# Reordered the float32r hi/lo split work around the first expert matmuls and the second half of the context transposes on TensorE, ScalarE and VectorE

A Trainium2 kernel in raw Bass, reviewed for correctness before it was run.

## The reference

~~~python
import numpy as np
import jax
import jax.numpy as jnp
def _softmax(x, axis=-1):
    return jax.nn.softmax(x, axis=axis)
def _gelu(x):
    return jax.nn.gelu(x, approximate=True)
def _silu(x):
    return jax.nn.silu(x)
def _sigmoid(x):
    return jax.nn.sigmoid(x)
def _layernorm(x, axis=-1, eps=1e-05):
    m = jnp.mean(x, axis=axis, keepdims=True)
    v = jnp.var(x, axis=axis, keepdims=True)
    return (x - m) / jnp.sqrt(v + eps)
def _scatter_add(tgt, idx, src, axis=0):
    return tgt.at[idx].add(src)
def _segment_sum(src, seg, n):
    return jax.ops.segment_sum(src, seg, n)
kernel_name = 'mk_xattn_ffn_d1_seqx_r8_5ab14e'
def setup_inputs(seed: int=0):
    np.random.seed(seed)
    _w = jnp.asarray
    def _rec_inputs():
        import jax
        import jax.numpy as jnp
        _rk = jax.random.key(seed)
        x = -0.000125 + 0.9999 * jax.random.normal(jax.random.fold_in(_rk, 1), (4, 256, 256), jnp.float32)
        _lenS = 256 - jax.random.randint(jax.random.fold_in(_rk, 7), (4,), 0, max(1, 256 // 4) + 1, jnp.int32)
        _lenS2 = 256 - jax.random.randint(jax.random.fold_in(_rk, 8), (4,), 0, max(1, 256 // 4) + 1, jnp.int32)
        itok_BxS_13_99985 = jax.random.randint(jax.random.fold_in(_rk, 11), (4, 256), 13, 99986, jnp.int32)
        _ctx_2048P = jax.random.normal(jax.random.fold_in(_rk, 12), (4, 16, 256), jnp.float32)
        _ctx_2048c = jax.random.dirichlet(jax.random.fold_in(_rk, 512), 0.3 * jnp.ones((16,), jnp.float32), (4, 256))
        _ctx_2048t = jnp.einsum('bsk,bkd->bsd', _ctx_2048c, _ctx_2048P)
        _ctx_2048t = _ctx_2048t * jax.lax.rsqrt(jnp.mean(jnp.square(_ctx_2048t)) + 1e-12) * 0.953939
        ctx_2048 = 6.82029e-06 + 0.0200006 * (_ctx_2048t + 0.3 * jax.random.normal(jax.random.fold_in(_rk, 612), (4, 256, 256), jnp.float32))
        return (x, itok_BxS_13_99985, ctx_2048)
    x, itok_BxS_13_99985, ctx_2048 = _rec_inputs()
    def _L0_xattn_setup():
        import jax, jax.numpy as jnp
        import numpy as np
        B, S, D = (4, 512, 256)
        E = 4
        F = 1024 // E
        VOCAB = 12500
        key = jax.random.key(seed)
        k1, k2, k3, k4, k5 = jax.random.split(key, 5)
        hidden_states = jax.random.normal(k1, (B, S, D), dtype=jnp.float32)
        token_ids = jax.random.randint(k2, (B, S), 0, VOCAB, dtype=jnp.int64)
        Wg = jax.random.normal(k3, (E, F, D), dtype=jnp.float32) * 0.02
        Wu = jax.random.normal(k4, (E, F, D), dtype=jnp.float32) * 0.02
        Wd = jax.random.normal(k5, (E, D, F), dtype=jnp.float32) * 0.02
        return {'hidden_states': hidden_states, 'token_ids': token_ids, 'Wg': Wg, 'Wu': Wu, 'Wd': Wd}
    _L0_xattn_all = _L0_xattn_setup()
    _L0_xattn_in = {k: v for k, v in _L0_xattn_all.items() if k in ()}
    del _L0_xattn_all
    def _L0_ffn_setup():
        import jax, jax.numpy as jnp
        import numpy as np
        BLOCK_SIZE = 32
        HIDDEN_SIZE = 256
        MLP_DIM = 2048
        NVFP4_LUT = jnp.array([0.0, 0.5, 1.0, 1.5, 2.0, 3.0, 4.0, 6.0, 0.0, -0.5, -1.0, -1.5, -2.0, -3.0, -4.0, -6.0], dtype=jnp.float32)
        def dequant_nvfp4(W_packed, scales, block=BLOCK_SIZE):
            N = W_packed.shape[0]
            low = W_packed & 15
            high = W_packed >> 4 & 15
            idx = jnp.stack([low, high], axis=-1).reshape(N, -1)
            vals = NVFP4_LUT[idx]
            K = vals.shape[1]
            vals = vals.reshape(N, K // block, block) * scales[:, :, None]
            return vals.reshape(N, K)
        key = jax.random.key(seed)
        ks = jax.random.split(key, 7)
        x = jax.random.normal(ks[0], (4, 32, HIDDEN_SIZE), dtype=jnp.float32)
        gate_W_packed = jax.random.randint(ks[1], (MLP_DIM, HIDDEN_SIZE // 2), 0, 32, dtype=jnp.int32)
        gate_scales = jax.random.uniform(ks[2], (MLP_DIM, HIDDEN_SIZE // BLOCK_SIZE), dtype=jnp.float32) * 0.1 + 0.001
        up_W_packed = jax.random.randint(ks[3], (MLP_DIM, HIDDEN_SIZE // 2), 0, 32, dtype=jnp.int32)
        up_scales = jax.random.uniform(ks[4], (MLP_DIM, HIDDEN_SIZE // BLOCK_SIZE), dtype=jnp.float32) * 0.1 + 0.001
        down_W_packed = jax.random.randint(ks[5], (HIDDEN_SIZE, MLP_DIM // 2), 0, 32, dtype=jnp.int32)
        down_scales = jax.random.uniform(ks[6], (HIDDEN_SIZE, MLP_DIM // BLOCK_SIZE), dtype=jnp.float32) * 0.1 + 0.001
        return {'x': x, 'gate_W_packed': gate_W_packed, 'gate_scales': gate_scales, 'up_W_packed': up_W_packed, 'up_scales': up_scales, 'down_W_packed': down_W_packed, 'down_scales': down_scales}
    _L0_ffn_all = _L0_ffn_setup()
    _L0_ffn_in = {k: v for k, v in _L0_ffn_all.items() if k in ('gate_W_packed', 'gate_scales', 'up_W_packed', 'up_scales', 'down_W_packed', 'down_scales')}
    del _L0_ffn_all
    return {'x': x, 'itok_BxS_13_99985': itok_BxS_13_99985, 'ctx_2048': ctx_2048, 'L0_ffn_gate_W_packed': _L0_ffn_in['gate_W_packed'], 'L0_ffn_gate_scales': _L0_ffn_in['gate_scales'], 'L0_ffn_up_W_packed': _L0_ffn_in['up_W_packed'], 'L0_ffn_up_scales': _L0_ffn_in['up_scales'], 'L0_ffn_down_W_packed': _L0_ffn_in['down_W_packed'], 'L0_ffn_down_scales': _L0_ffn_in['down_scales']}
def reference(x, itok_BxS_13_99985, ctx_2048, L0_ffn_gate_W_packed, L0_ffn_gate_scales, L0_ffn_up_W_packed, L0_ffn_up_scales, L0_ffn_down_W_packed, L0_ffn_down_scales):
    import jax
    import jax.numpy as jnp
    def _L0_xattn_ref(hidden_states, token_ids, Wg, Wu, Wd):
        import jax, jax.numpy as jnp
        import numpy as np
        B, S, D = (4, 512, 256)
        E = 4
        F = 1024 // E
        VOCAB = 12500
        tokens_per_expert = VOCAB // E
        tid = jnp.clip(token_ids, 0, VOCAB - 1)
        expert_ids = jnp.minimum(tid // tokens_per_expert, E - 1)
        out = jnp.zeros_like(hidden_states)
        for e in range(E):
            g = jax.nn.silu(jnp.einsum('bsd,fd->bsf', hidden_states, Wg[e]))
            u = jnp.einsum('bsd,fd->bsf', hidden_states, Wu[e])
            y = jnp.einsum('bsf,df->bsd', g * u, Wd[e])
            out = jnp.where((expert_ids == e)[..., None], y, out)
        return out
    def _L0_ffn_ref(x, gate_W_packed, gate_scales, up_W_packed, up_scales, down_W_packed, down_scales):
        import jax, jax.numpy as jnp
        import numpy as np
        BLOCK_SIZE = 32
        HIDDEN_SIZE = 256
        MLP_DIM = 2048
        NVFP4_LUT = jnp.array([0.0, 0.5, 1.0, 1.5, 2.0, 3.0, 4.0, 6.0, 0.0, -0.5, -1.0, -1.5, -2.0, -3.0, -4.0, -6.0], dtype=jnp.float32)
        def dequant_nvfp4(W_packed, scales, block=BLOCK_SIZE):
            N = W_packed.shape[0]
            low = W_packed & 15
            high = W_packed >> 4 & 15
            idx = jnp.stack([low, high], axis=-1).reshape(N, -1)
            vals = NVFP4_LUT[idx]
            K = vals.shape[1]
            vals = vals.reshape(N, K // block, block) * scales[:, :, None]
            return vals.reshape(N, K)
        B, S, H = x.shape
        xt = x.reshape(B * S, H)
        Wg = dequant_nvfp4(gate_W_packed, gate_scales)
        Wu = dequant_nvfp4(up_W_packed, up_scales)
        Wd = dequant_nvfp4(down_W_packed, down_scales)
        gate = jnp.einsum('th,nh->tn', xt, Wg)
        up = jnp.einsum('th,nh->tn', xt, Wu)
        gelu = jnp.tanh(0.7978845608028654 * (gate + 0.044715 * gate ** 3)) * gate * 0.5 + gate * 0.5
        inter = gelu * up
        out = jnp.einsum('tn,hn->th', inter, Wd)
        return out.reshape(B, S, H)
    x = x + _L0_xattn_ref(_layernorm(x, axis=-1), itok_BxS_13_99985, ctx_2048, ctx_2048, ctx_2048)
    x = x + _L0_ffn_ref(_layernorm(x, axis=-1), L0_ffn_gate_W_packed, L0_ffn_gate_scales, L0_ffn_up_W_packed, L0_ffn_up_scales, L0_ffn_down_W_packed, L0_ffn_down_scales)
    return x
_drawn_inputs = setup_inputs
def setup_inputs(seed=0):
    import zlib
    import numpy as np
    out = dict(_drawn_inputs(seed))
    spreads = {}
    factors = {}
    for name, (base, spread) in spreads.items():
        noise = np.random.default_rng([zlib.crc32(name.encode()), seed]).standard_normal(out[name].shape)
        drawn = base * np.exp(spread * noise) if base else spread * noise
        out[name] = jnp.asarray(drawn.astype(out[name].dtype))
    for name, factor in factors.items():
        out[name] = (out[name] * factor).astype(out[name].dtype)
    return out
~~~

## The kernel before

This version passed the check below.

~~~python
import concourse.bass as bass
from concourse import mybir
from contextlib import ExitStack
P = 128
TOKENS, D = 1024, 256
TT = TOKENS // P
KT = D // P
CHUNK = 512
CT = CHUNK // P
E = 4
EF = E * 256
QI = E * KT
EI = 2 * QI
PER_EXPERT = 12500 // E
EPS = 1e-5
WARM_UP = 10
N = 2048
NT = N // P
NPAIR = NT // 2
BLOCK = 32
FP4_SHIFT = 64.0
EARLY = 2
LATE = NPAIR - EARLY
H_AT = {6: 2, 7: 3, 15: 4, 16: 5}
W_AT = {8: 0, 9: 1, 12: 2, 13: 3}
STATS_AT = {1: (1, 0), 2: (1, 1), 10: (2, 0), 11: (2, 1)}
NORM_AT = {3: (1, 0), 4: (1, 1), 12: (2, 0), 13: (2, 1)}
MASK_AT = {4: 4, 5: 5, 6: 6, 7: 7}
DECODE_AT = {5: 0, 9: 1}
def xattn_ffn(nc, x, tok, ctx_w, gate_w, gate_s, up_w, up_s, down_w, down_s, out):
    fp32, f32r, bf16 = mybir.dt.float32, mybir.dt.float32r, mybir.dt.bfloat16
    i32, u16, fp8 = mybir.dt.int32, mybir.dt.uint16, mybir.dt.float8e4
    ALU, ACT = mybir.AluOpType, mybir.ActivationFunctionType
    ds = bass.ds
    stack = ExitStack()
    with stack:
        def sb(name, shape, dt):
            return stack.enter_context(nc.sbuf_tensor(name, shape, dt))
        def sem(name):
            return stack.enter_context(nc.semaphore(name))
        x_sb = sb("x_sb", [P, TT, D], fp32)
        ident = sb("ident", [P, P], fp32)
        neg_half = sb("neg_half", [P, TT], fp32)
        warm = sb("warm", [1, 2], fp32)
        stats = sb("stats", [P, TT, 6], fp32)
        mean_var = sb("mean_var", [P, TT, 2], fp32)
        var = sb("var", [P, TT], fp32)
        rstd = sb("rstd", [P, TT], fp32)
        ctx_sb = sb("ctx_sb", [P, TT * D], fp32)
        def all_masks(words):
            return words.bitcast(bf16).rearrange("p (j e t) -> p j e t", j=CT, e=E)
        d_pk = sb("d_pk", [P, KT * N // 2], i32)
        words = CT * E * P // 2
        small = d_pk[0:TT, words:]
        below = small[:, 0:2 * P].bitcast(fp32).rearrange("j (k t) -> j k t", k=2)
        mask_row = small[:, 2 * P:4 * P].bitcast(bf16).rearrange("j (e t) -> j e t", e=E)
        pick = small[:, 4 * P:8 * P].bitcast(bf16).rearrange("k (j t) -> k j t", j=TT)
        mask = (all_masks(d_pk[:, 0:words]), all_masks(ctx_sb[:, 0:words]))
        outT_sb = ctx_sb[:, 0:KT * CHUNK].rearrange("p (h t) -> p h t", h=KT)
        h_sb = sb("h_sb", [P, CT, D], fp32)
        cT_hi = sb("cT_hi", [P, KT, EF], f32r)
        cT_lo = sb("cT_lo", [P, KT, EF], f32r)
        hT_hi = sb("hT_hi", [P, KT, TOKENS], f32r)
        hT_lo = sb("hT_lo", [P, KT, TOKENS], f32r)
        act_sb = sb("act_sb", [P, 2, CHUNK], fp32)
        zeros = act_sb[:, 0, 0:CHUNK // 2].bitcast(bf16)
        prod_sb = [sb("prod0", [P, CHUNK], fp32), sb("prod1", [P, CHUNK], fp32), None]
        prod_hi = sb("prod_hi", [P, 3, CHUNK], f32r)
        prod_lo = sb("prod_lo", [P, 3, CHUNK], f32r)
        gu_pk = sb("gu_pk", [P, 2, NT * 128], i32)
        gu_sc = sb("gu_sc", [P, 2, NPAIR, 16], fp32)
        d_sc = sb("d_sc", [P, KT * N // BLOCK], fp32)
        d_scx = sb("d_scx", [P, KT, 128], fp32)
        code_hi = sb("code_hi", [P, 512], u16)
        code_lh = sb("code_lh", [P, 512], u16)
        code_mag = sb("code_mag", [P, 512], u16)
        code_sgn = sb("code_sgn", [P, 512], u16)
        gu_code = sb("gu_code", [P, 512], u16)
        d_code = sb("d_code", [P, 256], u16)
        gu_nat = sb("gu_nat", [P, 2, 2, D], fp32)
        tok_sb = gu_nat[0:TT, 0, 0, 0:P].bitcast(i32)
        d_nat = sb("d_nat", [P, KT, 2, P], fp32)
        prod_sb[2] = d_nat[:, :, :, :].rearrange("p h i n -> p (h i n)")
        wgu_hi = sb("wgu_hi", [P, 2, KT, N], f32r)
        wgu_lo = sb("wgu_lo", [P, 2, KT, N], f32r)
        wd_hi = sb("wd_hi", [P, NT * D], f32r)
        wd_lo = sb("wd_lo", [P, NT * D], f32r)
        bank = [stack.enter_context(nc.psum_tensor(f"bank{b}", [P, 512], fp32)) for b in range(8)]
        ps_z = bank[0:2]
        ps_y = (bank[4:6], bank[2:4])
        ps_gate, ps_up, ps_o = (bank[0], bank[2]), (bank[1], bank[3]), bank[4:6]
        ps_h, ps_w = bank[6], bank[7]
        ps_mask = bank[4:6] + bank[2:4] + bank[2:4] * 2
        ps_out = (bank[6], bank[7])
        s_tok = sem("s_tok")
        s_x, s_ctx = [sem("s_x0"), sem("s_x1"), sem("s_x2")], [sem("s_ctx0"), sem("s_ctx1")]
        s_gusc, s_dsc = sem("s_gusc"), sem("s_dsc")
        s_gupk, s_dpk = [sem("s_gupk0"), sem("s_gupk1")], sem("s_dpk")
        s_out = [sem(f"s_out{n}") for n in range(4)]
        warm_ok = sem("warm_ok")
        pick_ok, ident_ok, pow_ok = sem("pick_ok"), sem("ident_ok"), sem("pow_ok")
        scales_ok = sem("scales_ok")
        mask_step, mask_rows = sem("mask_step"), sem("mask_rows")
        mask_ps, mask_ok = sem("mask_ps"), sem("mask_ok")
        ln_step = sem("ln_step")
        var_ready = sem("var_ready")
        rstd_ready = sem("rstd_ready")
        cT_ps, cT_hi_ok, cT_lo_ok = sem("cT_ps"), sem("cT_hi_ok"), sem("cT_lo_ok")
        h_ready = sem("h_ready")
        h_ps, h_hi_ok, h_lo_ok = sem("h_ps"), sem("h_hi_ok"), sem("h_lo_ok")
        z_ready = sem("z_ready")
        silu_ready = sem("silu_ready")
        a_ready = sem("a_ready")
        am_ready = sem("am_ready")
        a_hi_ok, a_lo_ok = sem("a_hi_ok"), sem("a_lo_ok")
        y_done = sem("y_done")
        x1_ready = sem("x1_ready")
        gu_step, d_step = sem("gu_step"), sem("d_step")
        gu_codes, d_codes = sem("gu_codes"), sem("d_codes")
        gu_nat_ok, d_nat_ok = sem("gu_nat_ok"), sem("d_nat_ok")
        w_ps, w_hi_ok, w_lo_ok = sem("w_ps"), sem("w_hi_ok"), sem("w_lo_ok")
        gate_ready, up_ready = sem("gate_ready"), sem("up_ready")
        gelu_ready = sem("gelu_ready")
        inter_ready = sem("inter_ready")
        i_hi_ok, i_lo_ok = sem("i_hi_ok"), sem("i_lo_ok")
        o_ready = sem("o_ready")
        outT_ok = sem("outT_ok")
        out_ps = sem("out_ps")
        res_ready = sem("res_ready")
        def piece_gu_late(t, m):
            return 2 * EARLY + 3 * t + 1 + m
        def piece_d_early(t):
            return 2 * EARLY + 3 * t
        def piece_d_late(t):
            return 2 * EARLY + 2 * LATE + t
        def piece_d(t):
            return piece_d_early(t) if t < LATE else piece_d_late(t)
        def h_bank(piece):
            return ps_w if piece in (1, 3) else ps_h
        def gu_bank(m, piece):
            return ps_h if m == 1 and piece >= 2 * EARLY else ps_w
        def finished(batch, half):
            t0 = CT * (batch % 2)
            return slice(2 * half, 2 * half + 2) if batch == 0 else slice(t0, t0 + CT)
        x_v = x.rearrange("(j p) d -> p j d", p=P)
        out_v = out.rearrange("(j p) d -> p j d", p=P)
        chunk_cols = [slice(c * CHUNK, (c + 1) * CHUNK) for c in range(2)]
        block = stack.enter_context(nc.Block())
        @block.sync
        def _(sp):
            ctx_v = ctx_w.rearrange("(b p) c -> p b c", p=P)
            ctx_blocks = ctx_sb[:, :].rearrange("p (b c) -> p b c", b=TT)
            for half in range(2):
                tiles = slice(2 * half, 2 * half + 2)
                sp.dma_start(x_sb[:, tiles, :], x_v[:, tiles, :]).then_inc(s_x[half], 16)
            sp.dma_start(tok_sb[:, :], tok.rearrange("(j p) -> j p", p=P)).then_inc(s_tok, 16)
            for half in range(2):
                blocks = slice(CT * half, CT * half + CT)
                sp.dma_start(ctx_blocks[:, blocks, :], ctx_v[:, blocks, :]).then_inc(s_ctx[half], 16)
            sp.dma_start(x_sb[:, CT:TT, :], x_v[:, CT:TT, :]).then_inc(s_x[2], 16)
            for m, s in enumerate((gate_s, up_s)):
                sp.dma_start(gu_sc[:, m, :, :],
                             s.rearrange("(p g i) b -> p g (i b)", g=NPAIR, i=2)).then_inc(s_gusc, 16)
            sp.dma_start(d_sc[:, :].rearrange("p (h b) -> p h b", h=KT),
                         down_s.rearrange("(h p) b -> p h b", p=P)).then_inc(s_dsc, 16)
            for part in range(2):
                cols = slice(part * N // 2, (part + 1) * N // 2)
                for m, w in enumerate((gate_w, up_w)):
                    sp.dma_start(gu_pk[:, m, cols],
                                 w.rearrange("(p i) c -> p (i c)", i=NT)[:, cols]).then_inc(s_gupk[part], 16)
            sp.wait_ge(mask_ok, TT)
            sp.wait_ge(am_ready, QI)
            sp.dma_start(d_pk[:, :].rearrange("p (h c) -> p h c", h=KT),
                         down_w.rearrange("(h p) c -> p h c", p=P)).then_inc(s_dpk, 16)
            for n in range(4):
                sp.wait_ge(res_ready, n + 1)
                sp.dma_start(out_v[:, 2 * n:2 * n + 2, :], x_sb[:, 2 * n:2 * n + 2, :]).then_inc(s_out[n], 16)
            for n in range(4):
                sp.wait_ge(s_out[n], 16)
        @block.gpsimd
        def _(pool):
            nc.gpsimd.memset(zeros[:, :], 0.0).then_inc(warm_ok, 1)
            nc.gpsimd.memset(pick[:, :, :], 0.0).then_inc(pick_ok, 1)
            nc.gpsimd.memset(ident[:, :], 0.0).then_inc(ident_ok, 1)
            nc.gpsimd.memset(neg_half[:, :], -0.5).then_inc(pow_ok, 1)
            pool.wait_ge(pick_ok, 1)
            nc.gpsimd.affine_select(out=pick[:, :, :], in_=pick[:, :, :], compare_op=ALU.not_equal, fill=1.0,
                                    base=0, pattern=[[-1, TT], [0, P]], channel_multiplier=1).then_inc(pick_ok, 1)
            pool.wait_ge(ident_ok, 1)
            nc.gpsimd.affine_select(out=ident[:, :], in_=ident[:, :], compare_op=ALU.not_equal, fill=1.0,
                                    base=0, pattern=[[-1, P]], channel_multiplier=1).then_inc(ident_ok, 1)
            pool.wait_ge(pow_ok, 1)
            def inv_std(batch, half=1):
                pool.wait_ge(var_ready, half + 1 if batch == 0 else batch + 2)
                t = finished(batch, half)
                nc.gpsimd.tensor_tensor(rstd[:, t], var[:, t], neg_half[:, t], ALU.pow).then_inc(rstd_ready, 1)
            def masked(n):
                c, e = n // QI, n % QI // KT
                pool.wait_ge(a_ready, n + 1)
                if n % QI == 0:
                    pool.wait_ge(mask_ok, CT * (c + 1))
                item = prod_sb[n % 3][:, :].rearrange("p (j t) -> p j t", j=CT)
                nc.gpsimd.tensor_tensor(item, item, mask[c][:, :, e, :],
                                        ALU.mult).then_inc(am_ready, 1)
            def dequant_gu(g):
                pool.wait_ge(gu_codes, g + 1)
                for m in range(2):
                    nc.gpsimd.tensor_tensor(
                        gu_nat[:, m, :, :].rearrange("p i (b c) -> p (i b) c", c=BLOCK),
                        gu_code[:, 256 * m:256 * (m + 1)].bitcast(fp8).rearrange("p (b c) -> p b c", c=BLOCK),
                        gu_sc[:, m, g, :].unsqueeze(2).to_broadcast([P, 16, BLOCK]),
                        ALU.mult).then_inc(gu_nat_ok, 1)
            def dequant_d(g):
                pool.wait_ge(d_codes, g + 1)
                nc.gpsimd.tensor_tensor(
                    d_nat[:, :, :, :].rearrange("p h i q -> p h q i"),
                    d_code[:, :].bitcast(fp8).rearrange("p (h q i) -> p h q i", h=KT, i=2),
                    d_scx[:, :, :].unsqueeze(3).to_broadcast([P, KT, P, 2]),
                    ALU.mult).then_inc(d_nat_ok, 1)
            def lo_inter(n, u):
                pool.wait_ge(i_hi_ok, n + 1)
                nc.gpsimd.tensor_tensor(prod_lo[:, 1 - u, :], prod_sb[1 - u][:, :], prod_hi[:, 1 - u, :].bitcast(fp32),
                                        ALU.subtract).then_inc(i_lo_ok, 1)
            inv_std(0, 0)
            inv_std(0, 1)
            masked(0)
            masked(1)
            masked(2)
            inv_std(1)
            pool.wait_ge(s_gusc, 32)
            nc.gpsimd.tensor_scalar(gu_sc[:, :, :, :].rearrange("p m g b -> p (m g b)"),
                                    gu_sc[:, :, :, :].rearrange("p m g b -> p (m g b)"),
                                    FP4_SHIFT, 1.0, ALU.mult, ALU.mult).then_inc(scales_ok, 1)
            pool.wait_ge(s_dsc, 16)
            nc.gpsimd.tensor_scalar(d_scx[:, :, :].rearrange("p h (b s) -> p (h b) s", s=2),
                                    d_sc[:, :].unsqueeze(2).to_broadcast([P, KT * N // BLOCK, 2]),
                                    FP4_SHIFT, 1.0, ALU.mult, ALU.mult).then_inc(scales_ok, 1)
            pool.wait_ge(scales_ok, 2)
            for n in range(3, EI):
                masked(n)
                if n in DECODE_AT:
                    dequant_gu(DECODE_AT[n])
                if n == 11:
                    inv_std(2)
            dequant_d(0)
            for t in range(NPAIR):
                if t < LATE:
                    dequant_gu(t + EARLY)
                lo_inter(2 * t, 0)
                if t + 1 < NPAIR:
                    dequant_d(t + 1)
                lo_inter(2 * t + 1, 1)
                if t == 1:
                    inv_std(3)
            with pool.Fori(NPAIR, 2 * NPAIR) as t:
                for u in range(2):
                    lo_inter(2 * t + u, u)
        def products(psum, terms, first=True, last=True):
            n = 0
            for w_hi, w_lo, m_hi, m_lo in terms:
                for w, m in ((w_hi, m_hi), (w_hi, m_lo), (w_lo, m_hi)):
                    mm = nc.tensor.matmul(psum, w, m, start=first and n == 0,
                                          stop=last and n == 3 * len(terms) - 1, skip_group_check=True)
                    n += 1
            return mm
        @block.tensor
        def _(pe):
            def spread_mask(j):
                if j >= CT:
                    pe.wait_ge(mask_ok, j - 1)
                nc.tensor.matmul(ps_mask[j][:, :], pick[:, j, :], mask_row[:, :, :],
                                 start=True, stop=True).then_inc(mask_ps, 1)
            def transpose_h(piece, psum, taken=None):
                pe.wait_ge(h_ready, CT * (piece // 2 + 1))
                if taken is not None:
                    pe.wait_ge(h_lo_ok, taken)
                for j in range(CT):
                    mm = nc.tensor.transpose(psum[:, j * P:(j + 1) * P],
                                             h_sb[:, j, piece % 2 * P:(piece % 2 + 1) * P], ident[:, :])
                mm.then_inc(h_ps, 1)
            def transpose_gu(g, m, piece):
                psum = gu_bank(m, piece)
                if piece:
                    pe.wait_ge(w_lo_ok, piece - 1 if psum is ps_h else piece)
                pe.wait_ge(gu_nat_ok, 2 * g + m + 1)
                for kt in range(KT):
                    for i in range(2):
                        c = (2 * kt + i) * P
                        mm = nc.tensor.transpose(psum[:, c:c + P], gu_nat[:, m, i, kt * P:(kt + 1) * P],
                                                 ident[:, :])
                mm.then_inc(w_ps, 1)
            def transpose_d(g, piece):
                pe.wait_ge(w_lo_ok, piece - 1 if g and g <= LATE else piece)
                pe.wait_ge(d_nat_ok, g + 1)
                for i in range(2):
                    for hb in range(KT):
                        c = (2 * i + hb) * P
                        mm = nc.tensor.transpose(ps_w[:, c:c + P], d_nat[:, hb, i, :], ident[:, :])
                mm.then_inc(w_ps, 1)
            def expert_in(n):
                c, q = n // QI, n % QI
                if n >= 2:
                    pe.wait_ge(a_ready, n - 1)
                for kt in range(KT):
                    if n == QI:
                        pe.wait_ge(h_lo_ok, KT + kt + 1)
                    mm = products(ps_z[n % 2][:, :],
                                  [(cT_hi[:, kt, q * P:(q + 1) * P], cT_lo[:, kt, q * P:(q + 1) * P],
                                    hT_hi[:, kt, chunk_cols[c]], hT_lo[:, kt, chunk_cols[c]])],
                                  first=kt == 0, last=kt == KT - 1)
                mm.then_inc(z_ready, 1)
            def first_expert_in():
                def part(w, m, kt, start=False, stop=False):
                    return nc.tensor.matmul(ps_z[0][:, :], w[:, kt, 0:P], m[:, kt, chunk_cols[0]],
                                            start=start, stop=stop)
                pe.wait_ge(cT_lo_ok, 1)
                pe.wait_ge(h_hi_ok, 1)
                part(cT_hi, hT_hi, 0, start=True)
                part(cT_lo, hT_hi, 0)
                pe.wait_ge(h_hi_ok, 2)
                part(cT_hi, hT_hi, 1)
                pe.wait_ge(h_lo_ok, 1)
                part(cT_hi, hT_lo, 0)
                pe.wait_ge(cT_lo_ok, 2)
                part(cT_lo, hT_hi, 1)
                pe.wait_ge(h_lo_ok, 2)
                part(cT_hi, hT_lo, 1, stop=True).then_inc(z_ready, 1)
            def expert_out(n):
                c, e, f = n // QI, n % QI // KT, n % KT
                pe.wait_ge(a_lo_ok, n + 1)
                for j in range(CT):
                    cols = slice(j * P, (j + 1) * P)
                    mm = products(ps_y[c][j // 2][:, j % 2 * D:(j % 2 + 1) * D],
                                  [(prod_hi[:, n % 3, cols], prod_lo[:, n % 3, cols],
                                    cT_hi[:, f, e * D:(e + 1) * D], cT_lo[:, f, e * D:(e + 1) * D])],
                                  first=n % QI == 0 and j % 2 == 0, last=n % QI == QI - 1)
                mm.then_inc(y_done, 1)
            def gate_up(n):
                c, i = n // NT, n % NT
                for m, (psum, ready) in enumerate(((ps_gate, gate_ready), (ps_up, up_ready))):
                    products(psum[n % 2][:, :],
                             [(wgu_hi[:, m, kt, i * P:(i + 1) * P], wgu_lo[:, m, kt, i * P:(i + 1) * P],
                               hT_hi[:, kt, chunk_cols[c]], hT_lo[:, kt, chunk_cols[c]]) for kt in range(KT)]
                             ).then_inc(ready, 1)
            def down(n):
                i, u = n % NT, 1 - n % 2
                w = [slice(i * D + hb * P, i * D + (hb + 1) * P) for hb in range(KT)]
                pe.wait_ge(i_hi_ok, n + 1)
                for hb in range(KT):
                    nc.tensor.matmul(ps_o[hb][:, :], wd_hi[:, w[hb]], prod_hi[:, u, :], start=i == 0, stop=False)
                    nc.tensor.matmul(ps_o[hb][:, :], wd_lo[:, w[hb]], prod_hi[:, u, :], start=False, stop=False)
                pe.wait_ge(i_lo_ok, n + 1)
                for hb in range(KT):
                    mm = nc.tensor.matmul(ps_o[hb][:, :], wd_hi[:, w[hb]], prod_lo[:, u, :], start=False,
                                          stop=i == NT - 1)
                    if i == NT - 1:
                        mm.then_inc(o_ready, 1)
            def transpose_out(c):
                pe.wait_ge(outT_ok, KT * (c + 1))
                for pair in range(2):
                    for j in range(2):
                        for hb in range(KT):
                            t = (2 * pair + j) * P
                            mm = nc.tensor.transpose(ps_out[pair][:, (2 * j + hb) * P:(2 * j + hb + 1) * P],
                                                     outT_sb[:, hb, t:t + P], ident[:, :])
                    mm.then_inc(out_ps, 1)
            pe.wait_ge(warm_ok, 1)
            for n in range(WARM_UP):
                nc.tensor.matmul(bank[6][:, :], zeros[:, 0:P], zeros[:, :], start=True, stop=True)
            pe.wait_ge(ident_ok, 2)
            def transpose_c(half):
                pe.wait_ge(s_ctx[half], 16)
                for kt in range(KT):
                    for b in range(4):
                        r = (4 * half + b) * D + kt * P
                        mm = nc.tensor.transpose(bank[2 * half + kt][:, b * P:(b + 1) * P],
                                                 ctx_sb[:, r:r + P], ident[:, :])
                    mm.then_inc(cT_ps, 1)
            transpose_c(0)
            for j in range(CT):
                pe.wait_ge(h_ready, j + 1)
                for kt, psum in enumerate((ps_h, ps_w)):
                    mm = nc.tensor.transpose(psum[:, j * P:(j + 1) * P],
                                             h_sb[:, j, kt * P:(kt + 1) * P], ident[:, :])
                    if j == CT - 1:
                        mm.then_inc(h_ps, 1)
            first_expert_in()
            pe.wait_ge(pick_ok, 2)
            pe.wait_ge(mask_rows, 1)
            for j in range(CT):
                spread_mask(j)
            expert_in(1)
            pe.wait_ge(mask_ok, CT)
            transpose_c(1)
            for n in range(2, EI):
                if n == QI // 2:
                    pe.wait_ge(cT_lo_ok, 4)
                expert_in(n)
                if n in H_AT:
                    transpose_h(H_AT[n], h_bank(H_AT[n]), taken=H_AT[n] if H_AT[n] > 3 else 2)
                if n >= 3:
                    expert_out(n - 3)
                if n in MASK_AT:
                    if n == min(MASK_AT):
                        pe.wait_ge(cT_lo_ok, 4)
                    spread_mask(MASK_AT[n])
                if n in W_AT:
                    transpose_gu(W_AT[n] // 2, W_AT[n] % 2, W_AT[n])
            expert_out(EI - 3)
            expert_out(EI - 2)
            transpose_h(H_AT[EI], ps_h, taken=H_AT[EI])
            expert_out(EI - 1)
            pe.wait_ge(h_lo_ok, 6)
            pe.wait_ge(w_lo_ok, 2)
            pe.wait_ge(a_ready, EI)
            for t in range(NPAIR):
                if t > 0:
                    pe.wait_ge(w_lo_ok, 2 * (t + 1) if t < EARLY else piece_gu_late(t - EARLY, 1) + 1)
                gate_up(2 * t)
                transpose_d(t, piece_d(t))
                if t > 0:
                    down(2 * t - 1)
                if t == 0:
                    pe.wait_ge(x1_ready, 4)
                if t == NPAIR - 1:
                    transpose_h(6, ps_h)
                    pe.wait_ge(w_lo_ok, piece_d(t) + 1)
                    transpose_h(7, ps_w)
                gate_up(2 * t + 1)
                if t < LATE:
                    transpose_gu(t + EARLY, 0, piece_gu_late(t, 0))
                else:
                    pe.wait_ge(w_lo_ok, piece_d(t) + 1)
                down(2 * t)
                if t < LATE:
                    transpose_gu(t + EARLY, 1, piece_gu_late(t, 1))
            pe.wait_ge(h_lo_ok, 8)
            for n in range(NT, 2 * NT):
                gate_up(n)
                if n == NT + 1:
                    transpose_out(0)
                down(n - 1)
            down(2 * NT - 1)
            transpose_out(1)
        @block.scalar
        def _(act):
            def hi_part(dst, src):
                return nc.scalar.activation(dst, src, ACT.Copy)
            def take_mask(j):
                act.wait_ge(mask_ps, j + 1)
                nc.scalar.copy(mask[j // CT][:, j % CT, :, :].rearrange("p e t -> p (e t)"),
                               ps_mask[j][:, :]).then_inc(mask_ok, 1)
            def hi_h(piece, psum):
                act.wait_ge(h_ps, piece + 1)
                hi_part(hT_hi[:, piece % 2, chunk_cols[piece // 2 % 2]], psum[:, :]).then_inc(h_hi_ok, 1)
            def silu(n):
                act.wait_ge(z_ready, n + 1)
                nc.scalar.activation(act_sb[:, n % 2, :], ps_z[n % 2][:, :], ACT.Silu).then_inc(silu_ready, 1)
            def hi_a(n):
                act.wait_ge(am_ready, n + 1)
                if n >= 3:
                    act.wait_ge(y_done, n - 2)
                hi_part(prod_hi[:, n % 3, :], prod_sb[n % 3][:, :]).then_inc(a_hi_ok, 1)
            def hi_gu(g, m, piece, psum=ps_w):
                act.wait_ge(w_ps, piece + 1)
                hi_part(wgu_hi[:, m, :, ds(g * D, D)],
                        psum[:, :].rearrange("p (k n) -> p k n", k=KT)).then_inc(w_hi_ok, 1)
            def hi_d(g, piece):
                act.wait_ge(w_ps, piece + 1)
                hi_part(wd_hi[:, ds(g * 2 * D, 2 * D)], ps_w[:, :]).then_inc(w_hi_ok, 1)
            def gelu(n, u):
                act.wait_ge(gate_ready, n + 1)
                nc.scalar.activation(act_sb[:, u, :], ps_gate[u][:, :],
                                     ACT.Gelu_apprx_tanh).then_inc(gelu_ready, 1)
            def hi_inter(n, u):
                act.wait_ge(inter_ready, n + 1)
                hi_part(prod_hi[:, 1 - u, :], prod_sb[1 - u][:, :]).then_inc(i_hi_ok, 1)
            def take_out(c):
                act.wait_ge(o_ready, KT * c + 1)
                nc.scalar.copy(outT_sb[:, 0, :], ps_o[0][:, :]).then_inc(outT_ok, 1)
            act.wait_ge(pow_ok, 1)
            nc.scalar.activation(warm[:, 0:1], neg_half[0:1, 0:1], ACT.Silu)
            def hi_c(half, kt):
                act.wait_ge(cT_ps, 2 * half + kt + 1)
                hi_part(cT_hi[:, kt, half * 512:half * 512 + 512], bank[2 * half + kt][:, :]).then_inc(cT_hi_ok, 1)
            hi_c(0, 0)
            hi_c(0, 1)
            hi_h(0, ps_h)
            hi_h(1, ps_w)
            silu(0)
            for j in range(CT):
                take_mask(j)
            silu(1)
            hi_c(1, 0)
            hi_a(0)
            hi_c(1, 1)
            for n in range(2, EI):
                silu(n)
                if n in H_AT:
                    hi_h(H_AT[n], h_bank(H_AT[n]))
                hi_a(n - 1)
                if n in MASK_AT:
                    take_mask(MASK_AT[n])
                if n in W_AT:
                    hi_gu(W_AT[n] // 2, W_AT[n] % 2, W_AT[n])
            hi_a(EI - 1)
            hi_h(H_AT[EI], ps_h)
            nc.scalar.activation(warm[:, 1:2], neg_half[0:1, 0:1], ACT.Gelu_apprx_tanh)
            def chunk0_pair(t, early, last=False):
                gelu(2 * t, 0)
                hi_d(t, piece_d_early(t) if early else piece_d_late(t))
                hi_inter(2 * t, 0)
                if last:
                    hi_h(6, ps_h)
                    hi_h(7, ps_w)
                gelu(2 * t + 1, 1)
                if early:
                    hi_gu(t + EARLY, 0, piece_gu_late(t, 0))
                hi_inter(2 * t + 1, 1)
                if early:
                    hi_gu(t + EARLY, 1, piece_gu_late(t, 1), ps_h)
            with act.Fori(0, LATE) as t:
                chunk0_pair(t, True)
            with act.Fori(LATE, NPAIR - 1) as t:
                chunk0_pair(t, False)
            chunk0_pair(NPAIR - 1, False, last=True)
            gelu(NT, 0)
            hi_inter(NT, 0)
            take_out(0)
            gelu(NT + 1, 1)
            hi_inter(NT + 1, 1)
            with act.Fori(NPAIR + 1, 2 * NPAIR) as t:
                for u in range(2):
                    gelu(2 * t + u, u)
                    hi_inter(2 * t + u, u)
            take_out(1)
        @block.vector
        def _(dve):
            tt, ts, stt = nc.vector.tensor_tensor, nc.vector.tensor_scalar, nc.vector.scalar_tensor_tensor
            def lo_part(dst, src, hi):
                return tt(dst, src, hi.bitcast(fp32), ALU.subtract)
            def ln_stats(batch, half):
                t0, base = CT * (batch % 2), 8 * batch
                for j in range(t0 + 2 * half, t0 + 2 * half + 2):
                    nc.vector.bn_stats(stats[:, j, :], x_sb[:, j, :]).then_inc(ln_step, 1)
                dve.wait_ge(ln_step, base + 4 * half + 2)
                for j in range(t0 + 2 * half, t0 + 2 * half + 2):
                    nc.vector.bn_aggr(mean_var[:, j, :], stats[:, j, :]).then_inc(ln_step, 1)
                if batch == 0 or half == 1:
                    dve.wait_ge(ln_step, base + 4 * half + 4)
                    tiles = finished(batch, half)
                    ts(var[:, tiles], mean_var[:, tiles, 1], EPS, None, ALU.add).then_inc(var_ready, 1)
            def normalise(batch, half):
                dve.wait_ge(rstd_ready, half + 1 if batch == 0 else batch + 2)
                for k in (2 * half, 2 * half + 1):
                    j = CT * (batch % 2) + k
                    ts(h_sb[:, k, :], x_sb[:, j, :], mean_var[:, j, 0:1], rstd[:, j:j + 1],
                       ALU.subtract, ALU.mult).then_inc(h_ready, 1)
            def lo_h(piece, psum):
                dve.wait_ge(h_hi_ok, piece + 1)
                kt, cols = piece % 2, chunk_cols[piece // 2 % 2]
                lo_part(hT_lo[:, kt, cols], psum[:, :], hT_hi[:, kt, cols]).then_inc(h_lo_ok, 1)
            def gated(n):
                if n >= 3:
                    dve.wait_ge(a_lo_ok, n - 2)
                dve.wait_ge(silu_ready, n + 1)
                tt(prod_sb[n % 3][:, :], act_sb[:, n % 2, :], ps_z[n % 2][:, :], ALU.mult).then_inc(a_ready, 1)
            def lo_a(n):
                dve.wait_ge(a_hi_ok, n + 1)
                lo_part(prod_lo[:, n % 3, :], prod_sb[n % 3][:, :], prod_hi[:, n % 3, :]).then_inc(a_lo_ok, 1)
            def residual1(c, pair):
                dve.wait_ge(y_done, QI * (c + 1))
                tiles = slice(CT * c + 2 * pair, CT * c + 2 * pair + 2)
                tt(x_sb[:, tiles, :], x_sb[:, tiles, :],
                   ps_y[c][pair][:, :].rearrange("p (j d) -> p j d", j=2), ALU.add).then_inc(x1_ready, 1)
            def decode(pk, n, shape, out_code, step, done, g):
                def v(tensor):
                    return tensor[:, 0:n].rearrange(shape[0], **shape[1])
                nib_hi, nib = v(code_hi), v(code_lh)
                shl, land, lor = ALU.logical_shift_left, ALU.bitwise_and, ALU.bitwise_or
                ts(nib_hi, pk, 4, 0x0f00, shl, land).then_inc(step, 1)
                dve.wait_ge(step, 4 * g + 1)
                stt(nib, pk, 0x000f, nib_hi, land, lor).then_inc(step, 1)
                dve.wait_ge(step, 4 * g + 2)
                ts(code_mag[:, 0:n], code_lh[:, 0:n], 2, 0x1c1c, shl, land).then_inc(step, 1)
                ts(code_sgn[:, 0:n], code_lh[:, 0:n], 4, 0x8080, shl, land).then_inc(step, 1)
                dve.wait_ge(step, 4 * g + 4)
                tt(out_code, code_mag[:, 0:n], code_sgn[:, 0:n], lor).then_inc(done, 1)
            gu_half = gu_pk[:, :, :].bitcast(u16).rearrange("p m (g c two) -> p m g c two", g=NPAIR, two=2)
            d_half = d_pk[:, :].bitcast(u16).rearrange("p (h q g two) -> p h g q two", h=KT, g=NPAIR, two=2)
            def decode_gu(g):
                decode(gu_half[:, :, ds(g, 1), :, 0], 512, ("p (m o c) -> p m o c", dict(m=2, o=1)),
                       gu_code[:, :], gu_step, gu_codes, g)
            def decode_d(g):
                decode(d_half[:, :, ds(g, 1), :, 0], 256, ("p (h o q) -> p h o q", dict(h=KT, o=1)),
                       d_code[:, :], d_step, d_codes, g)
            def lo_gu(g, m, piece, psum=ps_w):
                dve.wait_ge(w_hi_ok, piece + 1)
                cols = ds(g * D, D)
                lo_part(wgu_lo[:, m, :, cols], psum[:, :].rearrange("p (k n) -> p k n", k=KT),
                        wgu_hi[:, m, :, cols]).then_inc(w_lo_ok, 1)
            def lo_d(g, piece):
                dve.wait_ge(w_hi_ok, piece + 1)
                cols = ds(g * 2 * D, 2 * D)
                lo_part(wd_lo[:, cols], ps_w[:, :], wd_hi[:, cols]).then_inc(w_lo_ok, 1)
            for half in range(2):
                dve.wait_ge(s_x[half], 16)
                ln_stats(0, half)
            dve.wait_ge(s_tok, 16)
            for k in range(2):
                ts(below[:, k, :], tok_sb[:, :], float((k + 2) * PER_EXPERT), None,
                   ALU.is_lt).then_inc(mask_step, 1)
            ts(mask_row[:, 0, :], tok_sb[:, :], float(PER_EXPERT), None, ALU.is_lt)
            ts(mask_row[:, 3, :], tok_sb[:, :], float(3 * PER_EXPERT), None, ALU.is_ge)
            normalise(0, 0)
            normalise(0, 1)
            def lo_c(half, kt):
                dve.wait_ge(cT_hi_ok, 2 * half + kt + 1)
                cols = slice(half * 512, half * 512 + 512)
                lo_part(cT_lo[:, kt, cols], bank[2 * half + kt][:, :], cT_hi[:, kt, cols]).then_inc(cT_lo_ok, 1)
            for kt in range(KT):
                lo_c(0, kt)
                lo_h(kt, (ps_h, ps_w)[kt])
            dve.wait_ge(mask_step, 2)
            for k in range(2):
                op = stt(mask_row[:, k + 1, :], tok_sb[:, :], float((k + 1) * PER_EXPERT), below[:, k, :],
                         ALU.is_ge, ALU.mult)
            op.then_inc(mask_rows, 1)
            gated(0)
            dve.wait_ge(s_x[2], 16)
            dve.wait_ge(s_gupk[0], 32)
            for n in range(1, EI):
                gated(n)
                if n in H_AT:
                    lo_h(H_AT[n], h_bank(H_AT[n]))
                if n == 1:
                    lo_c(1, 0)
                lo_a(n - 1)
                if n == 1:
                    lo_c(1, 1)
                if n in W_AT:
                    lo_gu(W_AT[n] // 2, W_AT[n] % 2, W_AT[n])
                if n in DECODE_AT:
                    decode_gu(DECODE_AT[n])
                if n in (9, 10):
                    residual1(0, n - 9)
                if n == 10:
                    dve.wait_ge(x1_ready, 2)
                if n in STATS_AT:
                    ln_stats(*STATS_AT[n])
                if n in NORM_AT:
                    normalise(*NORM_AT[n])
            dve.wait_ge(s_dpk, 16)
            decode_d(0)
            lo_a(EI - 1)
            lo_h(H_AT[EI], ps_h)
            dve.wait_ge(s_gupk[1], 32)
            def multiply(n, u):
                dve.wait_ge(gelu_ready, n + 1)
                dve.wait_ge(up_ready, n + 1)
                tt(prod_sb[1 - u][:, :], act_sb[:, u, :], ps_up[u][:, :], ALU.mult).then_inc(inter_ready, 1)
            def chunk0_pair(t, early, first=False, last=False):
                if first:
                    residual1(1, 0)
                    residual1(1, 1)
                if early:
                    decode_gu(t + EARLY)
                multiply(2 * t, 0)
                lo_d(t, piece_d_early(t) if early else piece_d_late(t))
                if not last:
                    decode_d(t + 1)
                else:
                    lo_h(6, ps_h)
                    lo_h(7, ps_w)
                multiply(2 * t + 1, 1)
                if early:
                    lo_gu(t + EARLY, 0, piece_gu_late(t, 0))
                    lo_gu(t + EARLY, 1, piece_gu_late(t, 1), ps_h)
            chunk0_pair(0, True, first=True)
            dve.wait_ge(x1_ready, 4)
            ln_stats(3, 0)
            chunk0_pair(1, True)
            ln_stats(3, 1)
            chunk0_pair(2, True)
            normalise(3, 0)
            normalise(3, 1)
            with dve.Fori(3, LATE) as t:
                chunk0_pair(t, True)
            with dve.Fori(LATE, NPAIR - 1) as t:
                chunk0_pair(t, False)
            chunk0_pair(NPAIR - 1, False, last=True)
            def take_out(c):
                dve.wait_ge(o_ready, KT * c + 2)
                nc.vector.tensor_copy(outT_sb[:, 1, :], ps_o[1][:, :]).then_inc(outT_ok, 1)
            def residual2(c):
                for pair in range(2):
                    n = 2 * c + pair
                    tiles = slice(2 * n, 2 * n + 2)
                    dve.wait_ge(out_ps, n + 1)
                    tt(x_sb[:, tiles, :], x_sb[:, tiles, :],
                       ps_out[pair][:, :].rearrange("p (j h) -> p j h", j=2), ALU.add).then_inc(res_ready, 1)
            multiply(NT, 0)
            take_out(0)
            multiply(NT + 1, 1)
            residual2(0)
            with dve.Fori(NPAIR + 1, 2 * NPAIR) as t:
                for u in range(2):
                    multiply(2 * t + u, u)
            take_out(1)
            residual2(1)
_IN = [("x", (TOKENS, D), "float32"), ("itok_BxS_13_99985", (TOKENS,), "int32"), ("ctx_2048", (EF, D), "float32"),
       ("L0_ffn_gate_W_packed", (N, D // 2), "int32"), ("L0_ffn_gate_scales", (N, D // BLOCK), "float32"),
       ("L0_ffn_up_W_packed", (N, D // 2), "int32"), ("L0_ffn_up_scales", (N, D // BLOCK), "float32"),
       ("L0_ffn_down_W_packed", (D, N // 2), "int32"), ("L0_ffn_down_scales", (D, N // BLOCK), "float32")]
def kernel(**inputs):
    import numpy as np
    import concourse.bacc as bacc
    from concourse.bass_utils import run_bass_kernel_spmd
    nc = bacc.Bacc("TRN2", target_bir_lowering=False, num_devices=1)
    arrays, args = {}, []
    for name, shape, dtype in _IN:
        a = np.ascontiguousarray(inputs[name]).reshape(shape)
        arrays[f"in_{name}"] = a
        args.append(nc.dram_tensor(f"in_{name}", a.shape, mybir.dt.from_np(a.dtype), kind="ExternalInput").ap())
    args.append(nc.dram_tensor("out_x", (TOKENS, D), mybir.dt.float32, kind="ExternalOutput").ap())
    xattn_ffn(nc, *args)
    result = run_bass_kernel_spmd(nc, [arrays], core_ids=[0])
    return result.results[0]["out_x"].reshape(4, 256, 256)
~~~

## The change

The change shortens the start of the expert phase. The first expert matmul group now runs all terms that use the high part of the activations before it waits for their low parts. VectorE accordingly produces both context low parts before the two activation low parts. The second half of the context is needed only from expert step 4. Its transposes, high parts and low parts therefore move one step later on all three engines, so the first SiLU, gating and masking work is not held behind them.

~~~diff
--- before.py
+++ after.py
@@ -312,20 +312,17 @@
             def first_expert_in():
                 def part(w, m, kt, start=False, stop=False):
                     return nc.tensor.matmul(ps_z[0][:, :], w[:, kt, 0:P], m[:, kt, chunk_cols[0]],
                                             start=start, stop=stop)
-                pe.wait_ge(cT_lo_ok, 1)
-                pe.wait_ge(h_hi_ok, 1)
-                part(cT_hi, hT_hi, 0, start=True)
-                part(cT_lo, hT_hi, 0)
-                pe.wait_ge(h_hi_ok, 2)
-                part(cT_hi, hT_hi, 1)
-                pe.wait_ge(h_lo_ok, 1)
-                part(cT_hi, hT_lo, 0)
-                pe.wait_ge(cT_lo_ok, 2)
-                part(cT_lo, hT_hi, 1)
-                pe.wait_ge(h_lo_ok, 2)
-                part(cT_hi, hT_lo, 1, stop=True).then_inc(z_ready, 1)
+                for kt in range(KT):
+                    pe.wait_ge(cT_lo_ok, kt + 1)
+                    pe.wait_ge(h_hi_ok, kt + 1)
+                    part(cT_hi, hT_hi, kt, start=kt == 0)
+                    part(cT_lo, hT_hi, kt)
+                for kt in range(KT):
+                    pe.wait_ge(h_lo_ok, kt + 1)
+                    mm = part(cT_hi, hT_lo, kt, stop=kt == KT - 1)
+                mm.then_inc(z_ready, 1)
             def expert_out(n):
                 c, e, f = n // QI, n % QI // KT, n % KT
                 pe.wait_ge(a_lo_ok, n + 1)
                 for j in range(CT):
@@ -389,14 +386,15 @@
             pe.wait_ge(mask_rows, 1)
             for j in range(CT):
                 spread_mask(j)
             expert_in(1)
-            pe.wait_ge(mask_ok, CT)
-            transpose_c(1)
             for n in range(2, EI):
                 if n == QI // 2:
                     pe.wait_ge(cT_lo_ok, 4)
                 expert_in(n)
+                if n == 2:
+                    pe.wait_ge(mask_ok, CT)
+                    transpose_c(1)
                 if n in H_AT:
                     transpose_h(H_AT[n], h_bank(H_AT[n]), taken=H_AT[n] if H_AT[n] > 3 else 2)
                 if n >= 3:
                     expert_out(n - 3)
@@ -490,16 +488,18 @@
             silu(0)
             for j in range(CT):
                 take_mask(j)
             silu(1)
-            hi_c(1, 0)
             hi_a(0)
-            hi_c(1, 1)
             for n in range(2, EI):
                 silu(n)
                 if n in H_AT:
                     hi_h(H_AT[n], h_bank(H_AT[n]))
+                if n == 2:
+                    hi_c(1, 0)
                 hi_a(n - 1)
+                if n == 2:
+                    hi_c(1, 1)
                 if n in MASK_AT:
                     take_mask(MASK_AT[n])
                 if n in W_AT:
                     hi_gu(W_AT[n] // 2, W_AT[n] % 2, W_AT[n])
@@ -619,9 +619,10 @@
                 cols = slice(half * 512, half * 512 + 512)
                 lo_part(cT_lo[:, kt, cols], bank[2 * half + kt][:, :], cT_hi[:, kt, cols]).then_inc(cT_lo_ok, 1)
             for kt in range(KT):
                 lo_c(0, kt)
-                lo_h(kt, (ps_h, ps_w)[kt])
+            for kt, psum in enumerate((ps_h, ps_w)):
+                lo_h(kt, psum)
             dve.wait_ge(mask_step, 2)
             for k in range(2):
                 op = stt(mask_row[:, k + 1, :], tok_sb[:, :], float((k + 1) * PER_EXPERT), below[:, k, :],
                          ALU.is_ge, ALU.mult)
@@ -632,12 +633,12 @@
             for n in range(1, EI):
                 gated(n)
                 if n in H_AT:
                     lo_h(H_AT[n], h_bank(H_AT[n]))
-                if n == 1:
+                if n == 2:
                     lo_c(1, 0)
                 lo_a(n - 1)
-                if n == 1:
+                if n == 2:
                     lo_c(1, 1)
                 if n in W_AT:
                     lo_gu(W_AT[n] // 2, W_AT[n] % 2, W_AT[n])
                 if n in DECODE_AT:
~~~

## The check

The check is the build for the chip, then a run in the instruction-level simulator with its race detector on. The run must end, and the outputs must be finite and agree with the reference within bounds. The ways it can end:

A. it passes
B. a data race: two accesses to the same memory (SBUF, PSUM or DRAM) that nothing orders, a PSUM bank conflict among them
C. a semaphore race: a wait that different increments can meet, or an increment or clear that is not ordered with a wait and can change what the wait sees
D. deadlock or hang: instructions wait on each other for ever, whether the build finds the cycle, the simulator stops, or the run times out
E. NaN or inf turns up in an output or on the way
F. wrong values: finite, but they differ from the reference by more than the check allows
G. a read of memory that was never written or still holds another tile's data, or an access out of bounds
H. the build refuses the kernel: no space, an operand or instruction that the hardware rules do not allow, or a check of the builder such as low-precision accumulation
I. the chip stops the program with an error

## The review, before the run

The edit moves work and its waits on three in-order queues. The risks are a cyclic wait, a PSUM bank reused too early, and a read of `cT_hi`/`cT_lo` before it is written.

**Least trusted place: `transpose_c(1)` moved into trip `n == 2`.** It writes banks 2 and 3.
- Earlier users of those banks are `spread_mask(2)` and `spread_mask(3)`, read by `take_mask`. `pe.wait_ge(mask_ok, CT)` moved together with the transposes, so both reads are finished.
- That wait also covered banks 4 and 5 (masks 0 and 1) for `expert_out(0)`. The first `expert_out` is at n=3, still after it.
- `expert_in(2)` now precedes the wait. It writes only bank 0 and has its own `a_ready >= 1`.
- The next writer of bank 2 is `spread_mask(4)` at n=4. It follows `pe.wait_ge(cT_lo_ok, 4)`, so both `lo_c(1, *)` and, through `cT_hi_ok`, both `hi_c(1, *)` are done.

**First use of context columns 512 and up.** `expert_in(2)` and `expert_in(3)` read columns 256:384 and 384:512, which belong to half 0. `expert_in(4)` is the first to need half 1, and `n == QI // 2` waits for `cT_lo_ok >= 4`. `expert_out(0)` and `expert_out(1)` read columns 0:256. The writes of 512:1024 that run beside these reads are disjoint from them.

**Deadlock trace around n=2.**
- PE: `expert_in(2)` needs `a_ready` 1, then `mask_ok` 4, then `s_ctx[1]`, and gives `cT_ps` 3 and 4.
- ACT: the four `take_mask` calls, `silu(1)`, `hi_a(0)`, `silu(2)` (`z_ready` 3), `hi_c(1,0)` (`cT_ps` 3), `hi_a(1)` (`am_ready` 2), `hi_c(1,1)`.
- DVE: `gated(1)`, `lo_a(0)`, statistics, `gated(2)`, `lo_c(1,0)` (`cT_hi_ok` 3), `lo_a(1)` (`a_hi_ok` 2), `lo_c(1,1)` (`cT_hi_ok` 4).
- Pool: `masked(1)` needs only `a_ready` 2, which `gated(1)` gives. `masked(2)` follows `gated(2)`, and `inv_std(1)` then waits for `var_ready` 3 from the statistics at the end of DVE trip 2.
- The ACT and DVE orders match item for item, and each wait points to earlier work. At n=4 PE waits for DVE trip 2, which needs nothing from PE beyond `transpose_c(1)`. There is no cycle.

**`first_expert_in`.**
- It issues the same six matmuls: hi·hi and lo·hi for kt 0 and 1, then hi·lo for both.
- `start` is set only on the first and `stop` only on the last. `z_ready` is incremented once, on the last.
- Bank 0 was read by `hi_c(0,0)` and `lo_c(0,0)`; `cT_lo_ok >= 1` precedes the first write.
- Bank 1 is next written by `expert_in(1)`; `cT_lo_ok >= 2` was taken in the kt=1 trip.
- `hT_lo` is read only after `h_lo_ok` reaches 1 and then 2.
- DVE now runs `lo_c(0,0)`, `lo_c(0,1)`, `lo_h(0)`, `lo_h(1)`. ACT produces `hi_c(0,0)`, `hi_c(0,1)`, `hi_h(0)`, `hi_h(1)` in that order, so no wait is inverted.

**Counts.** `cT_ps`, `cT_hi_ok` and `cT_lo_ok` each end at 4. Each has one incrementing engine and monotone values. The `h_lo_ok` numbering is unchanged because pieces 0 and 1 keep their order.

**Aliased storage.** `mask[1]` lies in `ctx_sb[:, 0:1024]`, while `transpose_c(1)` reads columns 1024:2048, so the later transpose cannot meet `take_mask(4..7)`. The `d_pk` load still waits for `mask_ok` 8 and `am_ready` 8.

**PSUM collisions.** As the Trainium skill's PSUM page states, two engines must not access one bank and quadrant together, reads included. The ACT and DVE reads of banks 2, 3, 6 and 7 in `hi_c`/`lo_c` and `hi_h`/`lo_h` are serialised by `cT_hi_ok` and `h_hi_ok`. The `ps_z` banks keep their `a_ready` and `silu_ready` ordering. `act_sb` reuse is still ordered through `a_ready` and `z_ready`.

**Numerics and build.** Only the fp32 summation order of one group changes. There are no new shapes, dtypes or allocations.

A 95%, B 2%, C 0.5%, D 1%, E 0.2%, F 0.5%, G 0.4%, H 0.3%, I 0.1%.

Forecast: A.

## The result

The version passed the check.

## Which parts matter

Each of these was run through the same check:

- the change without its part at lines 316 to 327 (from `pe.wait_ge(cT_lo_ok, 1)`) of the kernel before: passed the check
- the change without its part at lines 393 to 394 (from `pe.wait_ge(mask_ok, CT)`) of the kernel before: failed with a data race ("PsumBankConflict: PSUM bank conflict (core 0): Activation READ(bank2) and the earlier PE WRITE(bank2) both use PSUM bank 2, partitions 0-31, and nothing orders them: the earlier instruction is PE instruction #60 and engine Activation is only synchronized with PE instructions through #56. Two engines may not access one 2048-byte PSUM bank within the same 32-partition quadrant at the same time, reads included and whether or not their bytes overlap (here partitions 0-127 on PE and 0-127 on Activation): the bank is one single-ported RAM per partition and the")
- the change without its part at lines 623 to 639 (from `lo_h(kt, (ps_h, ps_w)[kt])`) of the kernel before: passed the check

## Why

The version passed, so the moved waits and the moved work still match on all three queues.

**Second half of the context, banks 2 and 3.** These banks first hold masks 2 and 3, then `transpose_c(1)`, then masks 4 and 5.
- First hand-over: `pe.wait_ge(mask_ok, CT)` moved with the transposes into trip `n == 2`, so `take_mask(2)` and `take_mask(3)` have finished reading.
- Second hand-over: at `n == 4` PE takes `pe.wait_ge(cT_lo_ok, 4)` before `spread_mask(4)`. Each `lo_c` waited for its `cT_hi_ok`, so that value covers ScalarE's reads as well.
- First use of the new columns: `expert_in(4)` is the first to read column 512 or above, and the same wait stands before it. `expert_in(2)` and `expert_in(3)` read columns 256 to 511, which come from half 0.

**What the failing run shows.** The variant's text is not printed, but the message fits one reading: only the deletion of lines 393 and 394 was undone, and the inserted `n == 2` call stayed. `transpose_c(1)` then runs twice.

The PE matmuls and transposes, counted from 1, are:
- ten warm-ups, eight from `transpose_c(0)`, eight h transposes, six in `first_expert_in`, four masks and six in `expert_in(1)`: 42 in all;
- the first `transpose_c(1)`: 43 to 50;
- `expert_in(2)`: 51 to 56;
- the second `transpose_c(1)`: 57 to 64, of which 57 to 60 write bank 2.

In this variant `silu(2)` waits for `z_ready` 3, which #56 gives. `hi_c(1, 0)` then waits for `cT_ps` 3, which #46, the last of the first bank-2 group, had already given. So ScalarE reads bank 2 with nothing ordering it after #60, and "only synchronized with PE instructions through #56" matches. Had PE simply gone back to its old order, #57 to #60 would belong to `expert_in(3)`, which writes bank 1, and the printed message would not fit.

So `act.wait_ge(cT_ps, 2 * half + kt + 1)` is sound because each `transpose_c` half runs exactly once. In the version as changed #43 to #48 are `expert_in(2)`, and `transpose_c(1)` follows once, so `cT_ps` 3 marks the end of the one transpose group in bank 2, the group that `hi_c(1, 0)` reads.

**First expert group.** `cT_lo_ok >= 1` comes before the group's first write of bank 0, so `hi_c(0, 0)` and `lo_c(0, 0)` are done with it. The loops issue the same six products, with `start` on the first, `stop` on the last and one `z_ready`. The run without this part passed: the old matmul order also works with the new VectorE order, since every wait in it is met by ScalarE and VectorE work that waits for none of these matmuls.

**VectorE order.** The run without lines 623 to 639 passed too. There `lo_c(1, 0)` sits in trip 1, after `gated(1)`, and waits for `cT_hi_ok` 3. ScalarE gives that in `hi_c(1, 0)`, after `hi_a(0)` and `silu(2)` and once the bank-2 transposes of `transpose_c(1)` are done; these wait for the context load, `mask_ok` 4, `am_ready` 1 and `a_ready` 1 from `gated(0)`. `lo_c(1, 1)` also needs `hi_a(1)`, whose `am_ready` 2 follows from `gated(1)`. No wait leads to VectorE work that comes later in its queue.

**Not settled.** Among the variants not run are these three: `transpose_c(1)` without its `mask_ok` wait, `transpose_c(1)` after the `n == 4` wait (by the code that wait could then never be met), and ScalarE's part left out. No run shows whether the change is faster.

## On a chip

The pass gives values and ordering in the simulator, but no time on a chip, so the gain the reordering aims at is open; nothing shown measures it. Were an ordering of a PSUM bank wrong after all, and two engines met in one bank and quadrant, the Trainium skill's PSUM page says the chip does not stall: the run ends with an error status, and colliding reads mostly return wrong data.

## The review in hindsight

The forecast was right. The deciding step was at the place named least trusted: "`pe.wait_ge(mask_ok, CT)` moved together with the transposes, so both reads are finished", joined to `pe.wait_ge(cT_lo_ok, 4)` before `spread_mask(4)`. Together they order both ends of the reuse of banks 2 and 3, and the one failing variant broke in bank 2.

The item-by-item trace of ScalarE and VectorE around n=2 also stands. The variant with the old VectorE order passed as well, so that exact match of orders was not required for progress.

The count "`cT_ps`, `cT_hi_ok` and `cT_lo_ok` each end at 4" is what separates this version from the failing one, where by the count of PE instructions the transposes run twice and `cT_ps` would end at 6. There is no real flaw to name.

## What to carry to other kernels

When a producer is moved along a queue, check that the old call is gone as well as that the new one is there. A threshold wait that counts one round is met by the first round, so a repeated producer can let the reader run beside the second write; the message of the failing run fits exactly this. For each reused PSUM bank, list its writers in order and find the wait between one tenant's last reader and the next tenant's first write; a wait that guarded the moved code, or another that covers the same reads, must still stand before it in the queue, and likewise before any other code it guarded. Waits on growing counts can tolerate different orders on the two sides, so trace for a cycle, and check that each count still stands for the same work, before treating a difference in order as a fault.
